# A change to a kernel

A Trainium2 kernel in raw Bass. Each change is traced through the code before it is run; then its result is given, and at the end why.

## The inputs

From the reference program:

~~~python
kernel_name = 'mk_cond_seq_d2_seqx_r8_93f5f1'
~~~

The reference program's inputs, by name, type and shape:

~~~text
x: float32 [32, 128, 128]
cond_2048: float32 [32, 256]
mask_BxS_ik0: int32 [32, 128]
mask_BxSx1_fk1: float32 [32, 128, 1]
L0_cond_norm_scale: float32 [128]
L0_cond_norm_bias: float32 [128]
L0_cond_Wq: float32 [128, 128]
L0_cond_bq: float32 [128]
L0_cond_Wk: float32 [128, 128]
L0_cond_bk: float32 [128]
L0_cond_Wv: float32 [128, 128]
L0_cond_bv: float32 [128]
L0_cond_film_emb_W: float32 [256, 256]
L0_cond_film_emb_b: float32 [256]
L0_cond_film_norm_scale: float32 [128]
L0_cond_film_norm_bias: float32 [128]
L0_cond_film_out_W: float32 [128, 128]
L0_cond_film_out_b: float32 [128]
L1_cond_ln_w: float32 [128]
L1_cond_ln_b: float32 [128]
L1_cond_Wq: float32 [128, 128]
L1_cond_bq: float32 [128]
L1_cond_Wk: float32 [128, 128]
L1_cond_bk: float32 [128]
L1_cond_Wv: float32 [128, 128]
L1_cond_bv: float32 [128]
L1_cond_W_emb: float32 [256, 256]
L1_cond_b_emb: float32 [256]
L1_cond_ln2_w: float32 [128]
L1_cond_ln2_b: float32 [128]
L1_cond_W_out: float32 [128, 128]
L1_cond_b_out: float32 [128]
~~~

## The kernel

This version passes the check below. Parts that the changes do not touch are left out, as marked.

~~~python
from contextlib import ExitStack
import concourse.bass as bass
from concourse import mybir
F32 = mybir.dt.float32
F16 = mybir.dt.float16
BF16 = mybir.dt.bfloat16
I32 = mybir.dt.int32
ALU = mybir.AluOpType
ACT = mybir.ActivationFunctionType
AX = mybir.AxisListType
NSEQ, T, D, E = 32, 128, 128, 256
HEADS = (16, 8)
G = 4
SPL = NSEQ // G
NSTEP = 2 * SPL
EPS = 1e-5
Q, K, V, O = range(4)
NV = 10
V_G1, V_B1, V_BS, V_BT, V_G2, V_B2 = range(4, NV)
def cond_attention(nc, x, cond, mask0, mask1, vectors, weights, emb_w, out):
    ctx = ExitStack()
    with ctx:
        def sb(name, shape, dt=F32):
            return ctx.enter_context(nc.sbuf_tensor(name, shape, dt))
        def two(name, shape, dt=F32):
            return [sb(f"{name}{p}", shape, dt) for p in (0, 1)]
        def sem(name):
            return ctx.enter_context(nc.semaphore(name))
        ident = sb("ident", [128, 128])
# ... lines 30 to 39 left out
        w_lo = sb("w_lo", [128, 2, 3, 128], F16)
        w_emb = sb("w_emb", [128, 2, 2, 256])
        vec_rows = sb("vec_rows", [2 * NV, 128])
        vec_cols = sb("vec_cols", [128, 2 * NV])
        bias_row = sb("bias_row", [1, 2, 512])
        shift_rep = sb("shift_rep", [128, 2, 4])
        bias_hi = sb("bias_hi", [4, 2, 512], F16)
        bias_lo = sb("bias_lo", [4, 2, 512], F16)
        bias_part = sb("bias_part", [4, 2, 512], F16)
        bias2 = sb("bias2", [4, 2, 4, 128], F16)
        k_rows = sb("k_rows", [4, 2, 128], F16)
        ones_34 = sb("ones_34", [4, 1])
        mask_rows = sb("mask_rows", [4, NSTEP * G * T], BF16)
        bq_col = sb("bq_col", [128, 2])
        cond_sb = sb("cond_sb", [NSEQ, E])
        cond_half = sb("cond_half", [NSEQ, E])
        cond_tanh = sb("cond_tanh", [NSEQ, E])
        cond_silu = sb("cond_silu", [NSEQ, E])
        cond_t = sb("cond_t", [128, 2, NSEQ])
# ... lines 59 to 61 left out
        n_valid = sb("n_valid", [NSEQ, 3])
        valid0 = sb("valid0", [NSEQ, T])
        mterm1 = sb("mterm1", [NSEQ, T])
        mparts = sb("mparts", [NSEQ, 3, T], BF16)
        valid = sb("valid", [128, 2 * NSEQ])
        film_1s = sb("film_1s", [128, 2 * NSEQ])
        film_2s = sb("film_2s", [128, 2 * NSEQ])
# ... lines 69 to 72 left out
        x_now = two("x_now", [128, G, 128])
        x_sums = two("x_sums", [128, G, 6])
        x_stat = two("x_stat", [128, G, 2])
        x_adj = two("x_adj", [128, 2, G])
# ... lines 77 to 92 left out
        y_sb = two("y_sb", [128, 512])
        y_sums = two("y_sums", [128, G, 6])
        y_stat = two("y_stat", [128, G, 2])
# ... lines 96 to 101 left out
        bank = [ctx.enter_context(nc.psum_tensor(f"bank{b}", [128, 512], F32)) for b in range(8)]
        b_xt, b_q, b_k, b_v, b_kv, b_y0, b_y1, b_out = bank
        b_y = (b_y0, b_y1)
        x_copied = [sem(f"x_copied{i}") for i in (0, 1)]
        x_in = [sem(f"x_in{i}") for i in range(4)]
        x_now_in = [sem(f"x_now_in{i}") for i in (0, 1)]
        w_in = [sem(f"w_in{l}") for l in (0, 1)]
        vec_in, emb_in, cond_in, mask_in, brow_in, mrow_in = (
            sem(n) for n in ("vec_in", "emb_in", "cond_in", "mask_in", "brow_in", "mrow_in"))
# ... lines 111 to 113 left out
        R = {n: sem("r_" + n) for n in setup.split()}
        RL = {n: [sem(f"r_{n}{l}") for l in (0, 1)]
# ... lines 116 to 118 left out
        S = {n: sem("s_" + n) for n in names.split()}
        AHEAD = {n: 1 for n in "ekt ek kv at y qrsum ynorm ysums ystat yadj".split()}
        AHEAD.update({n: 2 for n in "yrstd z zt u th h out res".split()})
        def wait(eng, name, value):
            if isinstance(value, int) and value <= 0:
                return
            eng.wait_ge(S[name], value + AHEAD.get(name, 0))
        def wait_apart(eng, *pairs):
            on_register = [(name, eng.lower_val(value + AHEAD.get(name, 0))) for name, value in pairs
                           if not isinstance(value, int)]
            for name, value in pairs:
                if isinstance(value, int):
                    wait(eng, name, value)
            if on_register:
                eng.wait_ge(R["ones"], 1)
            for name, value in on_register:
                eng.wait_ge(S[name], value)
        def bodies(eng, body, late_setup=None):
            def single(t):
                body(t, t // 2, t % 2, *[(s // SPL if 0 <= s < NSTEP else None) for s in (t + 1, t, t - 1, t - 2)])
            single(0)
            if late_setup is not None:
                late_setup()
            single(1)
            with eng.Fori(0, SPL // 2 - 1) as pair:
                for j in (0, 1):
                    body(pair * 2 + (2 + j), pair + 1, j, 0, 0, 0, 0)
            for t in (SPL, SPL + 1):
                single(t)
            with eng.Fori(0, SPL // 2 - 2) as pair:
                for j in (0, 1):
                    body(pair * 2 + (SPL + 2 + j), pair + (SPL // 2 + 1), j, 1, 1, 1, 1)
            for t in range(NSTEP - 2, NSTEP + 2):
                single(t)
        def cols(t, n):
            return bass.ds(t * n, n)
        def one(i):
            return slice(i * 128, (i + 1) * 128)
        def flat(ap):
            return ap.rearrange("p b d -> p (b d)")
        def by_seq(ap):
            return ap.rearrange("p (b d) -> p b d", b=G)
        block = ctx.enter_context(nc.Block())
        @block.sync
        def _(sp):
            def load_x(dst, g, n, s):
                sp.dma_start(dst, x[g * G:(g + n) * G].rearrange("b t d -> t b d")).then_inc(s, 16)
            load_x(x_now[0][:, :, :], 0, 1, x_now_in[0])
            sp.dma_start(w_raw[:, 0], weights[:, 0]).then_inc(w_in[0], 16)
            load_x(x_now[1][:, :, :], 1, 1, x_now_in[1])
            for name, n in AHEAD.items():
                sp.sem_inc(S[name], n)
            for i in range(3):
                load_x(xs[:, i * G:(i + 1) * G, :], i, 1, x_in[i])
            sp.dma_start(w_raw[:, 1], weights[:, 1]).then_inc(w_in[1], 16)
            load_x(xs[:, 3 * G:NSEQ, :], 3, SPL - 3, x_in[3])
            def copy(s, p, *written):
                wait_apart(sp, ("xsums", s - 1), ("xnorm", s - 1), *written)
                sp.dma_start(x_now[p][:, :, :], xs[:, cols(s, G), :]).then_inc(x_copied[p], 16)
            for i in (2, 3):
                sp.wait_ge(x_in[i], 16)
                copy(i, i % 2)
            with sp.Fori(0, SPL // 2 - 2) as pair:
                for j in (0, 1):
                    copy(pair * 2 + (4 + j), j)
            with sp.Fori(0, SPL // 2) as pair:
                for j in (0, 1):
                    copy(pair * 2 + (SPL + j), j, ("res", pair * 2 + (1 + j)))
            with sp.Fori(0, SPL // 2) as pair:
                for j in (0, 1):
                    wait_apart(sp, ("res", pair * 2 + (SPL + 1 + j)))
                    sp.dma_start(out[bass.ds((pair * 2 + j) * G, G)].rearrange("b t d -> t b d"),
                                 xs[:, cols(pair * 2 + (SPL + j), G), :]).then_inc(S["dout"], 16)
            sp.wait_ge(S["dout"], 16 * SPL)
        @block.gpsimd
        def _(pool):
            made = [0]
            def step(ins):
                made[0] += 1
                ins.then_inc(R["pool_link"], 1)
                pool.wait_ge(R["pool_link"], made[0])
# ... lines 200 to 204 left out
            nc.gpsimd.tensor_copy(ident16[:], ident[:]).then_inc(R["ident"], 1)
            def shapes(l):
                h, dh = HEADS[l], 128 // HEADS[l]
                step(nc.gpsimd.affine_select(out=head_of[l][:], in_=ones[:, 0:h], pattern=[[-dh, h]], base=0,
                                             channel_multiplier=1, compare_op=ALU.is_ge, fill=0.0))
                step(nc.gpsimd.affine_select(out=head_of[l][:], in_=head_of[l][:], pattern=[[dh, h]], base=dh - 1,
                                             channel_multiplier=-1, compare_op=ALU.is_ge, fill=0.0))
                step(nc.gpsimd.affine_select(out=spread[l][:], in_=ones[0:G * h, :], pattern=[[1, 512]], base=0,
                                             channel_multiplier=-dh, compare_op=ALU.is_ge, fill=0.0))
                step(nc.gpsimd.affine_select(out=spread[l][:], in_=spread[l][:], pattern=[[-1, 512]], base=dh - 1,
                                             channel_multiplier=dh, compare_op=ALU.is_ge, fill=0.0))
                step(nc.gpsimd.tensor_copy(same_head[l][:, :].rearrange("c (h e) -> c h e", h=h),
                                           head_of[l][:, :].unsqueeze(2).broadcast_to([128, h, dh])))
                step(nc.gpsimd.tensor_copy(attn[l][0][:, :, 128:128 + h],
                                           head_of[l][:, :].unsqueeze(1).broadcast_to([128, G, h])))
                nc.gpsimd.tensor_copy(attn[l][1][:, :, 128:128 + h],
                                      head_of[l][:, :].unsqueeze(1).broadcast_to([128, G, h])
                                      ).then_inc(R[f"shapes{l}"], 1)
            def rstd(name, adj, rstd_, s):
                wait(pool, name + "adj", s + 1)
                nc.gpsimd.tensor_tensor(rstd_[:, :], adj[:, 1, :], neg_half[:, :], ALU.pow).then_inc(
                    S[name + "rstd"], 1)
            def norm(name, src, adj, rstd_, dst, s, done, *free):
                wait_apart(pool, (name + "rstd", s + 1), *free)
                for i in range(G):
                    last = nc.gpsimd.tensor_scalar(dst[:, i, :], src[:, i, :], adj[:, 0, i:i + 1], rstd_[:, i:i + 1],
                                                   ALU.add, ALU.mult)
                last.then_inc(S[done], 1)
            rstd("x", x_adj[0], x_rstd[0], 0)
            norm("x", x_now[0], x_adj[0], x_rstd[0], xn[0], 0, "xnorm")
            shapes(0)
            def body(t, m, p, n, a, b, c):
                q = 1 - p
                if c is not None:
                    rstd("y", y_adj[p], y_rstd[p], t - 2)
                    norm("y", by_seq(y_sb[p][:, :]), y_adj[p], y_rstd[p], yn[p], t - 2, "z",
                         ("zt", t - 3 if isinstance(t, int) else t - 2))
                if n is not None:
                    rstd("x", x_adj[q], x_rstd[q], t + 1)
                    norm("x", x_now[q], x_adj[q], x_rstd[q], xn[q], t + 1, "xnorm", ("xt", t))
                if a is not None:
                    wait_apart(pool, ("krsum", t + 1), ("ekt", t - 1))
                    for i in range(G):
                        last = nc.gpsimd.tensor_scalar(ekn_t[p][:, one(i)], ek_t[p][:, one(i)],
                                                       k_rsum[p][:, i:i + 1], 1.0, ALU.mult, ALU.mult)
                    last.then_inc(S["ekn"], 1)
            bodies(pool, body, lambda: shapes(1))
        @block.vector
        def _(dve):
            made = [0]
            def step(ins):
                made[0] += 1
                ins.then_inc(R["dve_link"], 1)
                dve.wait_ge(R["dve_link"], made[0])
            def stats(name, src, sums, stat, s, between=None):
                for i in range(G):
                    last = nc.vector.bn_stats(sums[:, i, :], src(i))
                last.then_inc(S[name + "sums"], 1)
                if between is not None:
                    between()
                wait_apart(dve, (name + "sums", s + 1))
                for i in range(G):
                    last = nc.vector.bn_aggr(stat[:, i, :], sums[:, i, :])
                last.then_inc(S[name + "stat"], 1)
            def vec(l, v):
                return vec_cols[:, l * NV + v:l * NV + v + 1]
            def weights_of(l):
                dve.wait_ge(R["ones"], 1)
                dve.wait_ge(w_in[l], 16)
                nc.vector.tensor_scalar(w_gain[:, l], w_raw[:, l, 0:3], vec(l, V_G1), 1.0, ALU.mult,
                                        ALU.mult).then_inc(RL["w_gain"][l], 1)
                nc.vector.tensor_scalar(shift_rep[:, l, :], ones[:, 0:4], vec(l, V_B1), 1.0, ALU.mult,
                                        ALU.mult).then_inc(RL["shift"][l], 1)
                dve.wait_ge(RL["w_hi"][l], 1)
                nc.vector.tensor_tensor(w_lo[:, l], w_gain[:, l], w_hi[:, l], ALU.subtract).then_inc(RL["w_lo"][l], 1)
            def biases_of(l, ps, ps_bq):
                dve.wait_ge(RL["bias_ps"][l], 1)
                step(nc.vector.tensor_copy(bias_hi[:, l], ps[0:4, :]))
                nc.vector.tensor_tensor(bias_lo[:, l], ps[0:4, :], bias_hi[:, l], ALU.subtract)
                step(nc.vector.tensor_scalar(bias_part[:, l], bias_hi[:, l], ident[0:4, 0:1], 1.0, ALU.mult, ALU.mult))
                step(nc.vector.scalar_tensor_tensor(out=bias2[:, l].rearrange("r n d -> r (n d)"), in0=bias_lo[:, l],
                                                    scalar=ident[0:4, 1:2], in1=bias_part[:, l], op0=ALU.mult,
                                                    op1=ALU.add))
                nc.vector.tensor_scalar(k_rows[:, l], bias2[:, l, K], ones_34[:, 0:1], 1.0, ALU.add, ALU.mult)
                nc.vector.tensor_tensor(bq_col[:, l:l + 1], ps_bq, vec(l, Q), ALU.add).then_inc(RL["biases"][l], 1)
            nc.vector.memset(ones16[:, :], 1.0).then_inc(R["ones16"], 1)
            nc.vector.memset(mask_rows[:, :], 1.0).then_inc(R["mask_ones"], 1)
            dve.wait_ge(R["cols_ps"], 1)
            nc.vector.tensor_copy(vec_cols[:, :], b_xt[:, 0:2 * NV]).then_inc(R["cols"], 1)
            dve.wait_ge(x_now_in[0], 16)
            stats("x", lambda i: x_now[0][:, i, :], x_sums[0], x_stat[0], 0)
            dve.wait_ge(R["cols"], 1)
            weights_of(0)
            dve.wait_ge(mask_in, 32)
            nc.vector.tensor_scalar(mparts[:, 0, :], mask0_i[:, :], 1, -3.0e38, ALU.is_equal, ALU.mult)
            nc.vector.tensor_scalar(mterm1[:, :], mask1_f[:, :], -1.0, 1.0, ALU.mult, ALU.add)
            step(nc.vector.tensor_scalar(valid_raw[:, :], mask0_i[:, :], 1, 1.0, ALU.not_equal, ALU.mult))
            nc.vector.tensor_scalar(mparts[:, 1, :], mterm1[:, :], -999424.0, 1.0, ALU.mult, ALU.mult)
            nc.vector.tensor_scalar(mparts[:, 2, :], mterm1[:, :], -576.0, 1.0, ALU.mult,
                                    ALU.mult).then_inc(R["mask_parts"], 1)
            step(nc.vector.tensor_reduce(n_valid[:, 0:1], valid_raw[:, :], AX.X, ALU.add))
            step(nc.vector.reciprocal(n_valid[:, 1:2], n_valid[:, 0:1]))
            step(nc.vector.tensor_scalar(n_valid[:, 2:3], n_valid[:, 1:2], 0.0, 1.0, ALU.mult, ALU.mult))
            nc.vector.tensor_scalar(valid0[:, :], valid_raw[:, :], n_valid[:, 2:3], None, ALU.add
                                    ).then_inc(R["valid0"], 1)
            dve.wait_ge(R["ident"], 1)
            nc.vector.tensor_tensor(ones_34[:, :], ident[0:4, 2:3], ident[0:4, 3:4], ALU.add)
            biases_of(0, b_q, b_v[:, 0:1])
            dve.wait_ge(R["valid_ps"], 1)
            nc.vector.tensor_copy(valid[:, :], b_kv[:, 0:2 * NSEQ]).then_inc(R["valid_cols"], 1)
            def late_setup():
                weights_of(1)
                dve.wait_ge(cond_in, 16)
                nc.vector.tensor_scalar(cond_half[:, :], cond_sb[:, :], 0.5, 1.0, ALU.mult, ALU.mult
                                        ).then_inc(R["cond_half"], 1)
                biases_of(1, b_kv, b_y1[:, 0:1])
                dve.wait_ge(R["cond_tanh"], 1)
                nc.vector.scalar_tensor_tensor(out=cond_silu[:, :], in0=cond_tanh[:, :], scalar=1.0,
                                               in1=cond_half[:, :], op0=ALU.add, op1=ALU.mult
                                               ).then_inc(R["cond_silu"], 1)
                dve.wait_ge(R["cond_ps"], 1)
                nc.vector.tensor_copy(cond_t[:, :, :], b_out[:, 0:64].rearrange("c (k b) -> c k b", k=2)
                                      ).then_inc(R["cond_cols"], 1)
                dve.wait_ge(R["film_ps"], 1)
                for l in (0, 1):
                    film = slice(l * NSEQ, (l + 1) * NSEQ)
                    sc, sh = b_y0[:, l * 64:l * 64 + 32], b_y0[:, l * 64 + 32:l * 64 + 64]
                    step(nc.vector.tensor_scalar(film_1s[:, film], sc, vec(l, V_BS), 1.0, ALU.add, ALU.add))
                    nc.vector.tensor_scalar(film_a[:, film], film_1s[:, film], vec(l, V_G2), 0.5, ALU.mult, ALU.mult)
                    step(nc.vector.tensor_scalar(film_2s[:, film], film_1s[:, film], vec(l, V_B2), 1.0,
                                                 ALU.mult, ALU.mult))
                    step(nc.vector.scalar_tensor_tensor(out=film_3s[:, film], in0=sh, scalar=vec(l, V_BT),
                                                        in1=film_2s[:, film], op0=ALU.add, op1=ALU.add))
                    last = nc.vector.tensor_scalar(film_b[:, film], film_3s[:, film], 0.5, 1.0, ALU.mult, ALU.mult)
                last.then_inc(R["film"], 1)
            def body(t, m, p, n, a, b, c):
                q = 1 - p
                if n is not None:
                    if isinstance(t, int) and t == 0:
                        dve.wait_ge(x_now_in[1], 16)
                    else:
                        dve.wait_ge(x_copied[q], (m + p) * 16)
                    if not (isinstance(t, int) and t == 0):
                        wait(dve, "xadj", t)
                    stats("x", lambda i: x_now[q][:, i, :], x_sums[q], x_stat[q], t + 1)
                if a is not None:
                    wait(dve, "xh", t + 1)
                    wait(dve, "qc", t - 1)
                    nc.vector.tensor_tensor(xl_t[p][:, :], b_xt[:, :], xh_t[p][:, :], ALU.subtract
                                            ).then_inc(S["xl"], 1)
                if b is not None:
                    wait(dve, "kv", t)
                    wait(dve, "y", t - 2 if isinstance(t, int) else t - 1)
                    nc.vector.tensor_tensor(attn[b][q][:, :, 0:128], by_seq(b_kv[:, :]),
                                            same_head[b][:, :].unsqueeze(1).broadcast_to([128, G, 128]),
                                            ALU.mult).then_inc(S["at"], 1)
                if a is not None:
                    h = HEADS[a]
# ... lines 363 to 369 left out
                    wait(dve, "qmaxt", t + 1)
                    nc.vector.tensor_copy(q_nmax_t[p][0:G * h, :], b_q[0:G * h, 0:64].bitcast(F16)
                                          ).then_inc(S["qmaxT"], 1)
                def k_reciprocal():
                    wait(dve, "kexp", t + 1)
                    wait(dve, "ekn", t - 1)
                    nc.vector.reciprocal(k_rsum[p][:, :], k_sum[p][:, :]).then_inc(S["krsum"], 1)
                if b is not None:
# ... lines 378 to 391 left out
                            q_rsum[q][:, 2 * e:2 * e + 2, 0:hb].unsqueeze(3).broadcast_to([128, 2, hb, 128 // hb]),
                            ALU.mult)
                    last.then_inc(S["ynorm"], 1)
                    wait(dve, "ynorm", t)
                    wait(dve, "yadj", t - 2 if isinstance(t, int) else t - 1)
                    stats("y", lambda i: y_sb[q][:, one(i)], y_sums[q], y_stat[q], t - 1,
                          k_reciprocal if a is not None else None)
                elif a is not None:
                    k_reciprocal()
                if c is not None:
                    wait(dve, "th", t - 1)
                    wait(dve, "out", t - 3 if isinstance(t, int) else t - 2)
                    nc.vector.scalar_tensor_tensor(out=h_t[p][:, :], in0=tanh_t[p][:, :], scalar=1.0,
                                                   in1=u_t[p][:, :], op0=ALU.add, op1=ALU.mult).then_inc(S["h"], 1)
                    wait(dve, "out", t - 1)
                    if isinstance(t, int) and t in (2, 3, 4):
                        dve.wait_ge(x_in[t - 2], 16)
                    nc.vector.tensor_tensor(flat(xs[:, cols(t + (SPL - 2 if c == 0 else -2), G), :]), b_out[:, :],
                                            flat(xs[:, cols(t - 2, G), :]), ALU.add).then_inc(S["res"], 1)
            bodies(dve, body, late_setup)
        @block.scalar
        def _(act):
            act.dma_start(vec_rows[:, :], vectors.rearrange("l v d -> (l v) d")).then_inc(vec_in, 16)
            act.dma_start(mask0_i[:, :], mask0).then_inc(mask_in, 16)
            act.dma_start(mask1_f[:, :], mask1.rearrange("b t one -> b (t one)")).then_inc(mask_in, 16)
            act.dma_start(bias_row[0:1], vectors[:, 0:4, :].rearrange("l v d -> l (v d)").unsqueeze(0)
                          ).then_inc(brow_in, 16)
            act.dma_start(cond_sb[:, :], cond).then_inc(cond_in, 16)
            act.dma_start(w_emb[:, :, :, :], emb_w).then_inc(emb_in, 16)
            def adjust(name, stat, adj, s):
                wait(act, name + "stat", s + 1)
                nc.scalar.activation(adj[:, 1, :], stat[:, :, 1], ACT.Copy, bias=EPS)
                nc.scalar.activation(adj[:, 0, :], stat[:, :, 0], ACT.Copy, scale=-1.0).then_inc(S[name + "adj"], 1)
            def high_parts(l):
                act.wait_ge(RL["w_gain"][l], 1)
                nc.scalar.copy(w_hi[:, l], w_gain[:, l]).then_inc(RL["w_hi"][l], 1)
            adjust("x", x_stat[0], x_adj[0], 0)
            high_parts(0)
            act.wait_ge(R["mask_parts"], 1)
            act.wait_ge(R["mask_ones"], 1)
            n = NSEQ * T
            act.dma_start(mask_rows[2:3, 0:n], mparts[:, 0, :]).then_inc(mrow_in, 16)
            act.dma_start(mask_rows[2:3, n:2 * n], mparts[:, 1, :]).then_inc(mrow_in, 16)
            act.dma_start(mask_rows[3:4, n:2 * n], mparts[:, 2, :]).then_inc(mrow_in, 16)
            act.wait_ge(R["valid_cols"], 1)
            act.wait_ge(RL["biases"][0], 1)
            def late_setup():
                high_parts(1)
                act.wait_ge(R["cond_half"], 1)
                nc.scalar.activation(cond_tanh[:, :], cond_half[:, :], ACT.Tanh).then_inc(R["cond_tanh"], 1)
                act.wait_ge(RL["biases"][1], 1)
                act.wait_ge(R["film"], 1)
            def body(t, m, p, n, a, b, c):
                q = 1 - p
                if b is not None:
                    wait(act, "ekt", t)
                    wait(act, "kv", t - 2 if isinstance(t, int) else t - 1)
                    nc.scalar.copy(ek[q][:, :], b_k[:, :]).then_inc(S["ek"], 1)
                if n is not None:
                    adjust("x", x_stat[q], x_adj[q], t + 1)
                if a is not None:
                    wait(act, "xt", t + 1)
                    wait(act, "qc", t - 1)
                    nc.scalar.copy(xh_t[p][:, :], b_xt[:, :]).then_inc(S["xh"], 1)
                if c is not None:
                    wait(act, "zt", t - 1)
                    wait(act, "h", t - 3 if isinstance(t, int) else t - 2)
                    for i in range(G):
                        col = (t - 2) * G + i
                        last = nc.scalar.activation(u_t[p][:, one(i)], b_out[:, one(i)],
                                                    ACT.Identity, bias=film_b[:, bass.ds(col, 1)],
                                                    scale=film_a[:, bass.ds(col, 1)])
                    last.then_inc(S["u"], 1)
                if a is not None:
                    wait(act, "kmax", t + 1)
                    wait(act, "ekn", t - 1)
                    for i in range(G):
                        last = nc.scalar.activation(ek_t[p][:, one(i)], b_k[:, one(i)],
                                                    ACT.Exp, bias=k_nmax[p][:, i:i + 1],
                                                    accum_out=k_sum[p][:, i:i + 1])
                    last.then_inc(S["kexp"], 1)
                if c is not None:
                    wait(act, "u", t - 1)
                    nc.scalar.activation(tanh_t[p][:, :], u_t[p][:, :], ACT.Tanh).then_inc(S["th"], 1)
                if a is not None:
                    wait(act, "v", t + 1)
                    wait(act, "kv", t - 1)
                    for i in range(G):
                        last = nc.scalar.activation(v_sb[p][:, one(i)], b_v[:, one(i)],
                                                    ACT.Copy, scale=valid[:, bass.ds(t * G + i, 1)])
                    last.then_inc(S["vs"], 1)
                    wait(act, "qc", t + 1)
                    wait(act, "y", t - 1)
                    nc.scalar.activation(eq_t[p][:, :], b_q[:, :], ACT.Exp, bias=bq_col[:, a:a + 1]
                                         ).then_inc(S["eq"], 1)
                if b is not None:
                    adjust("y", y_stat[q], y_adj[q], t - 1)
            bodies(act, body, late_setup)
        @block.tensor
        def _(pe):
            mm = nc.tensor.matmul
            def bias_products(l, ps, ps_bq):
                pe.wait_ge(brow_in, 16)
                pe.wait_ge(w_in[l], 16)
                pe.wait_ge(RL["shift"][l], 1)
                mm(ps[0:4, :], ones[0:1, 0:4], bias_row[0:1, l], start=True, stop=False)
                mm(ps[0:4, 0:384], shift_rep[:, l, :], w_raw[:, l, 0:3].rearrange("c n d -> c (n d)"),
                   start=False, stop=True)
                mm(ps_bq, w_raw[:, l, Q], shift_rep[:, l, 0:1], start=True, stop=True).then_inc(RL["bias_ps"][l], 1)
            pe.wait_ge(R["ident"], 1)
            pe.wait_ge(vec_in, 16)
            nc.tensor.transpose(b_xt[:, 0:2 * NV], vec_rows[:, :], ident[0:2 * NV, 0:2 * NV]).then_inc(R["cols_ps"], 1)
            bias_products(0, b_q, b_v[:, 0:1])
            pe.wait_ge(R["valid0"], 1)
            nc.tensor.transpose(b_kv[:, 0:32], valid0[:, :], ident[0:32, 0:32])
            nc.tensor.transpose(b_kv[:, 32:64], mask1_f[:, :], ident[0:32, 0:32]).then_inc(R["valid_ps"], 1)
            pe.wait_ge(R["cols"], 1)
            pe.wait_ge(RL["biases"][0], 1)
            pe.wait_ge(RL["w_lo"][0], 1)
            pe.wait_ge(R["shapes0"], 1)
            pe.wait_ge(R["ones16"], 1)
            pe.wait_ge(mrow_in, 48)
            def late_setup():
                bias_products(1, b_kv, b_y1[:, 0:1])
                pe.wait_ge(R["cond_silu"], 1)
                for k in (0, 1):
                    last = nc.tensor.transpose(b_out[:, 32 * k:32 + 32 * k], cond_silu[:, 128 * k:128 * k + 128],
                                               ident[0:32, 0:32])
                last.then_inc(R["cond_ps"], 1)
                pe.wait_ge(R["cond_cols"], 1)
                pe.wait_ge(emb_in, 16)
                for l in (0, 1):
                    for part in (0, 1):
                        o = l * 64 + part * 32
                        for k in (0, 1):
                            last = mm(b_y0[:, o:o + 32], w_emb[:, l, k, part * 128:part * 128 + 128], cond_t[:, k, :],
                                      start=(k == 0), stop=(k == 1))
                last.then_inc(R["film_ps"], 1)
                pe.wait_ge(R["film"], 1)
                pe.wait_ge(RL["biases"][1], 1)
                pe.wait_ge(RL["w_lo"][1], 1)
                pe.wait_ge(R["shapes1"], 1)
            def add_bias(ps, l, n, stop=False):
                mm(by_seq(ps[:, :]), ones16[:, :], bias2[0:2, l, n].unsqueeze(1).broadcast_to([2, G, 128]),
                   start=True, stop=stop)
            def body(t, m, p, n, a, b, c):
                q = 1 - p
                if b is not None:
                    wait(pe, "ekn", t)
# ... lines 541 to 572 left out
                if a is not None:
# ... lines 574 to 576 left out
                    mm(b_k[:, :], wl[:, K], xh_t[p][:, :], start=False, stop=False)
                    wait(pe, "xl", t + 1)
                    mm(b_k[:, :], wh[:, K], xl_t[p][:, :], start=False, stop=True).then_inc(S["k"], 1)
                if b is not None:
                    w = 128 + HEADS[b]
                    wait(pe, "at", t)
                    wait(pe, "eq", t)
# ... lines 584 to 589 left out
                if a is not None:
# ... lines 591 to 595 left out
                        mm(b_v[:, one(i)], xh_t[p][:, one(i)], wl[:, V], start=False, stop=False)
                        last = mm(b_v[:, one(i)], xl_t[p][:, one(i)], wh[:, V], start=False, stop=(i == G - 1))
                    last.then_inc(S["v"], 1)
                    wait_apart(pe, ("qmax", t + 1))
                    nc.tensor.transpose(b_q[0:G * h, 0:64].bitcast(F16), q_nmax[p][:, 0:G * h], ident16[:, :]
                                        ).then_inc(S["qmaxt"], 1)
                    wait(pe, "qmaxT", t + 1)
# ... lines 603 to 606 left out
                        last = mm(b_q[:, one(i)], spread[a][:, one(i)], q_nmax_t[p][0:G * h, :], start=False,
                                  stop=(i == G - 1))
                    last.then_inc(S["qc"], 1)
                if c is not None:
                    wait(pe, "u", t - 1)
                    wait(pe, "h", t - 1)
                    add_bias(b_out, c, O)
                    for i in range(G):
                        last = mm(b_out[:, one(i)], h_t[p][:, one(i)], w_raw[:, c, O], start=False, stop=(i == G - 1))
                    last.then_inc(S["out"], 1)
            bodies(pe, body, late_setup)
_VECTORS = [["bq", "bk", "bv", "film_out_b", "norm_scale", "norm_bias", "film_emb_b", "film_norm_scale",
             "film_norm_bias"],
            ["bq", "bk", "bv", "b_out", "ln_w", "ln_b", "b_emb", "ln2_w", "ln2_b"]]
_WEIGHTS = [["Wq", "Wk", "Wv", "film_out_W"], ["Wq", "Wk", "Wv", "W_out"]]
_EMB = ["film_emb_W", "W_emb"]
def kernel(**inputs):
# ... lines 624 to 626 left out
    def of(l, name):
        return _np.asarray(inputs[f"L{l}_cond_{name}"])
# ... lines 629 to 639 left out
    for name, value in given.items():
        a = _np.ascontiguousarray(value)
        arrays[f"in_{name}_dram"] = a
        aps[name] = nc.dram_tensor(f"in_{name}_dram", a.shape, mybir.dt.from_np(a.dtype), kind="ExternalInput").ap()
    out = nc.dram_tensor("out_0_dram", (NSEQ, T, D), F32, kind="ExternalOutput").ap()
# ... lines 645 to 649 left out
~~~

## The check

Each version is built for the chip and then run in the instruction-level simulator with its race detector on. The run must end, and the outputs must be finite and agree with the reference within bounds. A version can fail by a data race, a semaphore race, a deadlock, NaN or inf, wrong values, a read of memory that it has not written, or a refusal by the build. The simulator fills memory that was never written with NaN and refuses most reads of bytes that still belong to an earlier tile.

## Change 1, to the kernel above

~~~diff
--- before.py
+++ after.py
@@ -44,10 +44,10 @@
         bias_row = sb("bias_row", [1, 2, 512])
         shift_rep = sb("shift_rep", [128, 2, 4])
         bias_hi = sb("bias_hi", [4, 2, 512], F16)
-        bias_lo = sb("bias_lo", [4, 2, 512], F16)
         bias_part = sb("bias_part", [4, 2, 512], F16)
         bias2 = sb("bias2", [4, 2, 4, 128], F16)
         k_rows = sb("k_rows", [4, 2, 128], F16)
+        plus_minus = sb("plus_minus", [4, 1])
         ones_34 = sb("ones_34", [4, 1])
         mask_rows = sb("mask_rows", [4, NSTEP * G * T], BF16)
         bq_col = sb("bq_col", [128, 2])
@@ -62,7 +62,8 @@
         n_valid = sb("n_valid", [NSEQ, 3])
         valid0 = sb("valid0", [NSEQ, T])
         mterm1 = sb("mterm1", [NSEQ, T])
-        mparts = sb("mparts", [NSEQ, 3, T], BF16)
+        mparts = sb("mparts", [NSEQ, 4, T], BF16)
+        ones_rows = sb("ones_rows", [2 * NSEQ, 2, T], BF16)
         valid = sb("valid", [128, 2 * NSEQ])
         film_1s = sb("film_1s", [128, 2 * NSEQ])
         film_2s = sb("film_2s", [128, 2 * NSEQ])
@@ -133,12 +134,11 @@
                 eng.wait_ge(R["ones"], 1)
             for name, value in on_register:
                 eng.wait_ge(S[name], value)
-        def bodies(eng, body, late_setup=None):
-            def single(t):
-                body(t, t // 2, t % 2, *[(s // SPL if 0 <= s < NSTEP else None) for s in (t + 1, t, t - 1, t - 2)])
-            single(0)
-            if late_setup is not None:
-                late_setup()
+        def bodies(eng, body, extra):
+            def single(t, extra=None):
+                body(t, t // 2, t % 2, *[(s // SPL if 0 <= s < NSTEP else None) for s in (t + 1, t, t - 1, t - 2)],
+                     extra=extra or (lambda point: None))
+            single(0, extra)
             single(1)
             with eng.Fori(0, SPL // 2 - 1) as pair:
                 for j in (0, 1):
@@ -166,6 +166,9 @@
             load_x(x_now[0][:, :, :], 0, 1, x_now_in[0])
             sp.dma_start(w_raw[:, 0], weights[:, 0]).then_inc(w_in[0], 16)
             load_x(x_now[1][:, :, :], 1, 1, x_now_in[1])
+            sp.wait_ge(R["mask_ones"], 1)
+            for j in (0, 1):
+                sp.dma_start(mask_rows[j:j + 1, :], ones_rows[:, j, :]).then_inc(mrow_in, 16)
             for name, n in AHEAD.items():
                 sp.sem_inc(S[name], n)
             for i in range(3):
@@ -233,7 +236,7 @@
             rstd("x", x_adj[0], x_rstd[0], 0)
             norm("x", x_now[0], x_adj[0], x_rstd[0], xn[0], 0, "xnorm")
             shapes(0)
-            def body(t, m, p, n, a, b, c):
+            def body(t, m, p, n, a, b, c, extra=lambda point: None):
                 q = 1 - p
                 if c is not None:
                     rstd("y", y_adj[p], y_rstd[p], t - 2)
@@ -248,7 +251,8 @@
                         last = nc.gpsimd.tensor_scalar(ekn_t[p][:, one(i)], ek_t[p][:, one(i)],
                                                        k_rsum[p][:, i:i + 1], 1.0, ALU.mult, ALU.mult)
                     last.then_inc(S["ekn"], 1)
-            bodies(pool, body, lambda: shapes(1))
+                extra(0)
+            bodies(pool, body, lambda point: shapes(1))
         @block.vector
         def _(dve):
             made = [0]
@@ -256,12 +260,10 @@
                 made[0] += 1
                 ins.then_inc(R["dve_link"], 1)
                 dve.wait_ge(R["dve_link"], made[0])
-            def stats(name, src, sums, stat, s, between=None):
+            def stats(name, src, sums, stat, s):
                 for i in range(G):
                     last = nc.vector.bn_stats(sums[:, i, :], src(i))
                 last.then_inc(S[name + "sums"], 1)
-                if between is not None:
-                    between()
                 wait_apart(dve, (name + "sums", s + 1))
                 for i in range(G):
                     last = nc.vector.bn_aggr(stat[:, i, :], sums[:, i, :])
@@ -275,32 +277,34 @@
                                         ALU.mult).then_inc(RL["w_gain"][l], 1)
                 nc.vector.tensor_scalar(shift_rep[:, l, :], ones[:, 0:4], vec(l, V_B1), 1.0, ALU.mult,
                                         ALU.mult).then_inc(RL["shift"][l], 1)
+            def low_parts(l):
                 dve.wait_ge(RL["w_hi"][l], 1)
                 nc.vector.tensor_tensor(w_lo[:, l], w_gain[:, l], w_hi[:, l], ALU.subtract).then_inc(RL["w_lo"][l], 1)
             def biases_of(l, ps, ps_bq):
                 dve.wait_ge(RL["bias_ps"][l], 1)
                 step(nc.vector.tensor_copy(bias_hi[:, l], ps[0:4, :]))
-                nc.vector.tensor_tensor(bias_lo[:, l], ps[0:4, :], bias_hi[:, l], ALU.subtract)
-                step(nc.vector.tensor_scalar(bias_part[:, l], bias_hi[:, l], ident[0:4, 0:1], 1.0, ALU.mult, ALU.mult))
-                step(nc.vector.scalar_tensor_tensor(out=bias2[:, l].rearrange("r n d -> r (n d)"), in0=bias_lo[:, l],
+                step(nc.vector.tensor_scalar(bias_part[:, l], bias_hi[:, l], plus_minus[:, 0:1], 1.0, ALU.mult,
+                                             ALU.mult))
+                step(nc.vector.scalar_tensor_tensor(out=bias2[:, l].rearrange("r n d -> r (n d)"), in0=ps[0:4, :],
                                                     scalar=ident[0:4, 1:2], in1=bias_part[:, l], op0=ALU.mult,
                                                     op1=ALU.add))
                 nc.vector.tensor_scalar(k_rows[:, l], bias2[:, l, K], ones_34[:, 0:1], 1.0, ALU.add, ALU.mult)
                 nc.vector.tensor_tensor(bq_col[:, l:l + 1], ps_bq, vec(l, Q), ALU.add).then_inc(RL["biases"][l], 1)
             nc.vector.memset(ones16[:, :], 1.0).then_inc(R["ones16"], 1)
-            nc.vector.memset(mask_rows[:, :], 1.0).then_inc(R["mask_ones"], 1)
+            nc.vector.memset(ones_rows[:, :, :], 1.0).then_inc(R["mask_ones"], 1)
+            nc.vector.memset(mparts[:, 1, :], 0.0)
             dve.wait_ge(R["cols_ps"], 1)
             nc.vector.tensor_copy(vec_cols[:, :], b_xt[:, 0:2 * NV]).then_inc(R["cols"], 1)
+            dve.wait_ge(R["cols"], 1)
+            weights_of(0)
             dve.wait_ge(x_now_in[0], 16)
             stats("x", lambda i: x_now[0][:, i, :], x_sums[0], x_stat[0], 0)
-            dve.wait_ge(R["cols"], 1)
-            weights_of(0)
             dve.wait_ge(mask_in, 32)
             nc.vector.tensor_scalar(mparts[:, 0, :], mask0_i[:, :], 1, -3.0e38, ALU.is_equal, ALU.mult)
             nc.vector.tensor_scalar(mterm1[:, :], mask1_f[:, :], -1.0, 1.0, ALU.mult, ALU.add)
             step(nc.vector.tensor_scalar(valid_raw[:, :], mask0_i[:, :], 1, 1.0, ALU.not_equal, ALU.mult))
-            nc.vector.tensor_scalar(mparts[:, 1, :], mterm1[:, :], -999424.0, 1.0, ALU.mult, ALU.mult)
-            nc.vector.tensor_scalar(mparts[:, 2, :], mterm1[:, :], -576.0, 1.0, ALU.mult,
+            nc.vector.tensor_scalar(mparts[:, 2, :], mterm1[:, :], -999424.0, 1.0, ALU.mult, ALU.mult)
+            nc.vector.tensor_scalar(mparts[:, 3, :], mterm1[:, :], -576.0, 1.0, ALU.mult,
                                     ALU.mult).then_inc(R["mask_parts"], 1)
             step(nc.vector.tensor_reduce(n_valid[:, 0:1], valid_raw[:, :], AX.X, ALU.add))
             step(nc.vector.reciprocal(n_valid[:, 1:2], n_valid[:, 0:1]))
@@ -309,22 +313,32 @@
                                     ).then_inc(R["valid0"], 1)
             dve.wait_ge(R["ident"], 1)
             nc.vector.tensor_tensor(ones_34[:, :], ident[0:4, 2:3], ident[0:4, 3:4], ALU.add)
+            step(nc.vector.tensor_tensor(plus_minus[:, :], ident[0:4, 0:1], ident[0:4, 1:2], ALU.subtract))
             biases_of(0, b_q, b_v[:, 0:1])
+            low_parts(0)
             dve.wait_ge(R["valid_ps"], 1)
             nc.vector.tensor_copy(valid[:, :], b_kv[:, 0:2 * NSEQ]).then_inc(R["valid_cols"], 1)
-            def late_setup():
-                weights_of(1)
-                dve.wait_ge(cond_in, 16)
-                nc.vector.tensor_scalar(cond_half[:, :], cond_sb[:, :], 0.5, 1.0, ALU.mult, ALU.mult
-                                        ).then_inc(R["cond_half"], 1)
-                biases_of(1, b_kv, b_y1[:, 0:1])
-                dve.wait_ge(R["cond_tanh"], 1)
-                nc.vector.scalar_tensor_tensor(out=cond_silu[:, :], in0=cond_tanh[:, :], scalar=1.0,
-                                               in1=cond_half[:, :], op0=ALU.add, op1=ALU.mult
-                                               ).then_inc(R["cond_silu"], 1)
-                dve.wait_ge(R["cond_ps"], 1)
-                nc.vector.tensor_copy(cond_t[:, :, :], b_out[:, 0:64].rearrange("c (k b) -> c k b", k=2)
-                                      ).then_inc(R["cond_cols"], 1)
+            dve.wait_ge(x_now_in[1], 16)
+            stats("x", lambda i: x_now[1][:, i, :], x_sums[1], x_stat[1], 1)
+            def extra_setup(point):
+                if point == 0:
+                    dve.wait_ge(cond_in, 16)
+                    nc.vector.tensor_scalar(cond_half[:, :], cond_sb[:, :], 0.5, 1.0, ALU.mult, ALU.mult
+                                            ).then_inc(R["cond_half"], 1)
+                    weights_of(1)
+                elif point == 1:
+                    dve.wait_ge(R["cond_tanh"], 1)
+                    nc.vector.scalar_tensor_tensor(out=cond_silu[:, :], in0=cond_tanh[:, :], scalar=1.0,
+                                                   in1=cond_half[:, :], op0=ALU.add, op1=ALU.mult
+                                                   ).then_inc(R["cond_silu"], 1)
+                    low_parts(1)
+                    dve.wait_ge(R["cond_ps"], 1)
+                    nc.vector.tensor_copy(cond_t[:, :, :], b_out[:, 0:64].rearrange("c (k b) -> c k b", k=2)
+                                          ).then_inc(R["cond_cols"], 1)
+                else:
+                    biases_of(1, b_kv, b_y1[:, 0:1])
+                    film_columns()
+            def film_columns():
                 dve.wait_ge(R["film_ps"], 1)
                 for l in (0, 1):
                     film = slice(l * NSEQ, (l + 1) * NSEQ)
@@ -337,21 +351,14 @@
                                                         in1=film_2s[:, film], op0=ALU.add, op1=ALU.add))
                     last = nc.vector.tensor_scalar(film_b[:, film], film_3s[:, film], 0.5, 1.0, ALU.mult, ALU.mult)
                 last.then_inc(R["film"], 1)
-            def body(t, m, p, n, a, b, c):
+            def body(t, m, p, n, a, b, c, extra=lambda point: None):
                 q = 1 - p
-                if n is not None:
-                    if isinstance(t, int) and t == 0:
-                        dve.wait_ge(x_now_in[1], 16)
-                    else:
-                        dve.wait_ge(x_copied[q], (m + p) * 16)
-                    if not (isinstance(t, int) and t == 0):
-                        wait(dve, "xadj", t)
-                    stats("x", lambda i: x_now[q][:, i, :], x_sums[q], x_stat[q], t + 1)
                 if a is not None:
                     wait(dve, "xh", t + 1)
                     wait(dve, "qc", t - 1)
                     nc.vector.tensor_tensor(xl_t[p][:, :], b_xt[:, :], xh_t[p][:, :], ALU.subtract
                                             ).then_inc(S["xl"], 1)
+                extra(0)
                 if b is not None:
                     wait(dve, "kv", t)
                     wait(dve, "y", t - 2 if isinstance(t, int) else t - 1)
@@ -370,6 +377,7 @@
                     wait(dve, "qmaxt", t + 1)
                     nc.vector.tensor_copy(q_nmax_t[p][0:G * h, :], b_q[0:G * h, 0:64].bitcast(F16)
                                           ).then_inc(S["qmaxT"], 1)
+                extra(1)
                 def k_reciprocal():
                     wait(dve, "kexp", t + 1)
                     wait(dve, "ekn", t - 1)
@@ -392,10 +400,11 @@
                             q_rsum[q][:, 2 * e:2 * e + 2, 0:hb].unsqueeze(3).broadcast_to([128, 2, hb, 128 // hb]),
                             ALU.mult)
                     last.then_inc(S["ynorm"], 1)
+                    if a is not None:
+                        k_reciprocal()
                     wait(dve, "ynorm", t)
                     wait(dve, "yadj", t - 2 if isinstance(t, int) else t - 1)
-                    stats("y", lambda i: y_sb[q][:, one(i)], y_sums[q], y_stat[q], t - 1,
-                          k_reciprocal if a is not None else None)
+                    stats("y", lambda i: y_sb[q][:, one(i)], y_sums[q], y_stat[q], t - 1)
                 elif a is not None:
                     k_reciprocal()
                 if c is not None:
@@ -403,12 +412,18 @@
                     wait(dve, "out", t - 3 if isinstance(t, int) else t - 2)
                     nc.vector.scalar_tensor_tensor(out=h_t[p][:, :], in0=tanh_t[p][:, :], scalar=1.0,
                                                    in1=u_t[p][:, :], op0=ALU.add, op1=ALU.mult).then_inc(S["h"], 1)
+                if not isinstance(t, int) or t + 2 < NSTEP:
+                    dve.wait_ge(x_copied[p], (m + 1) * 16)
+                    wait(dve, "xadj", t + 1)
+                    stats("x", lambda i: x_now[p][:, i, :], x_sums[p], x_stat[p], t + 2)
+                extra(2)
+                if c is not None:
                     wait(dve, "out", t - 1)
                     if isinstance(t, int) and t in (2, 3, 4):
                         dve.wait_ge(x_in[t - 2], 16)
                     nc.vector.tensor_tensor(flat(xs[:, cols(t + (SPL - 2 if c == 0 else -2), G), :]), b_out[:, :],
                                             flat(xs[:, cols(t - 2, G), :]), ALU.add).then_inc(S["res"], 1)
-            bodies(dve, body, late_setup)
+            bodies(dve, body, extra_setup)
         @block.scalar
         def _(act):
             act.dma_start(vec_rows[:, :], vectors.rearrange("l v d -> (l v) d")).then_inc(vec_in, 16)
@@ -425,34 +440,36 @@
             def high_parts(l):
                 act.wait_ge(RL["w_gain"][l], 1)
                 nc.scalar.copy(w_hi[:, l], w_gain[:, l]).then_inc(RL["w_hi"][l], 1)
+            high_parts(0)
             adjust("x", x_stat[0], x_adj[0], 0)
-            high_parts(0)
             act.wait_ge(R["mask_parts"], 1)
-            act.wait_ge(R["mask_ones"], 1)
-            n = NSEQ * T
-            act.dma_start(mask_rows[2:3, 0:n], mparts[:, 0, :]).then_inc(mrow_in, 16)
-            act.dma_start(mask_rows[2:3, n:2 * n], mparts[:, 1, :]).then_inc(mrow_in, 16)
-            act.dma_start(mask_rows[3:4, n:2 * n], mparts[:, 2, :]).then_inc(mrow_in, 16)
+            for l in (0, 1):
+                for j in (0, 1):
+                    act.dma_start(mask_rows[2 + j:3 + j, l * NSEQ * T:(l + 1) * NSEQ * T], mparts[:, 2 * l + j, :]
+                                  ).then_inc(mrow_in, 16)
             act.wait_ge(R["valid_cols"], 1)
             act.wait_ge(RL["biases"][0], 1)
-            def late_setup():
-                high_parts(1)
-                act.wait_ge(R["cond_half"], 1)
-                nc.scalar.activation(cond_tanh[:, :], cond_half[:, :], ACT.Tanh).then_inc(R["cond_tanh"], 1)
-                act.wait_ge(RL["biases"][1], 1)
-                act.wait_ge(R["film"], 1)
-            def body(t, m, p, n, a, b, c):
+            def extra_setup(point):
+                if point == 0:
+                    act.wait_ge(R["cond_half"], 1)
+                    nc.scalar.activation(cond_tanh[:, :], cond_half[:, :], ACT.Tanh).then_inc(R["cond_tanh"], 1)
+                    high_parts(1)
+                else:
+                    act.wait_ge(RL["biases"][1], 1)
+                    act.wait_ge(R["film"], 1)
+            def body(t, m, p, n, a, b, c, extra=lambda point: None):
                 q = 1 - p
+                if n is not None:
+                    adjust("x", x_stat[q], x_adj[q], t + 1)
                 if b is not None:
                     wait(act, "ekt", t)
                     wait(act, "kv", t - 2 if isinstance(t, int) else t - 1)
                     nc.scalar.copy(ek[q][:, :], b_k[:, :]).then_inc(S["ek"], 1)
-                if n is not None:
-                    adjust("x", x_stat[q], x_adj[q], t + 1)
                 if a is not None:
                     wait(act, "xt", t + 1)
                     wait(act, "qc", t - 1)
                     nc.scalar.copy(xh_t[p][:, :], b_xt[:, :]).then_inc(S["xh"], 1)
+                extra(0)
                 if c is not None:
                     wait(act, "zt", t - 1)
                     wait(act, "h", t - 3 if isinstance(t, int) else t - 2)
@@ -486,7 +503,8 @@
                                          ).then_inc(S["eq"], 1)
                 if b is not None:
                     adjust("y", y_stat[q], y_adj[q], t - 1)
-            bodies(act, body, late_setup)
+                extra(1)
+            bodies(act, body, extra_setup)
         @block.tensor
         def _(pe):
             mm = nc.tensor.matmul
@@ -510,31 +528,34 @@
             pe.wait_ge(RL["w_lo"][0], 1)
             pe.wait_ge(R["shapes0"], 1)
             pe.wait_ge(R["ones16"], 1)
-            pe.wait_ge(mrow_in, 48)
-            def late_setup():
-                bias_products(1, b_kv, b_y1[:, 0:1])
-                pe.wait_ge(R["cond_silu"], 1)
-                for k in (0, 1):
-                    last = nc.tensor.transpose(b_out[:, 32 * k:32 + 32 * k], cond_silu[:, 128 * k:128 * k + 128],
-                                               ident[0:32, 0:32])
-                last.then_inc(R["cond_ps"], 1)
-                pe.wait_ge(R["cond_cols"], 1)
-                pe.wait_ge(emb_in, 16)
-                for l in (0, 1):
-                    for part in (0, 1):
-                        o = l * 64 + part * 32
-                        for k in (0, 1):
-                            last = mm(b_y0[:, o:o + 32], w_emb[:, l, k, part * 128:part * 128 + 128], cond_t[:, k, :],
-                                      start=(k == 0), stop=(k == 1))
-                last.then_inc(R["film_ps"], 1)
-                pe.wait_ge(R["film"], 1)
-                pe.wait_ge(RL["biases"][1], 1)
-                pe.wait_ge(RL["w_lo"][1], 1)
-                pe.wait_ge(R["shapes1"], 1)
+            pe.wait_ge(mrow_in, 96)
+            def extra_setup(point):
+                if point == 0:
+                    bias_products(1, b_kv, b_y1[:, 0:1])
+                elif point == 1:
+                    pe.wait_ge(R["cond_silu"], 1)
+                    for k in (0, 1):
+                        last = nc.tensor.transpose(b_out[:, 32 * k:32 + 32 * k], cond_silu[:, 128 * k:128 * k + 128],
+                                                   ident[0:32, 0:32])
+                    last.then_inc(R["cond_ps"], 1)
+                else:
+                    pe.wait_ge(R["cond_cols"], 1)
+                    pe.wait_ge(emb_in, 16)
+                    for l in (0, 1):
+                        for part in (0, 1):
+                            o = l * 64 + part * 32
+                            for k in (0, 1):
+                                last = mm(b_y0[:, o:o + 32], w_emb[:, l, k, part * 128:part * 128 + 128],
+                                          cond_t[:, k, :], start=(k == 0), stop=(k == 1))
+                    last.then_inc(R["film_ps"], 1)
+                    pe.wait_ge(R["film"], 1)
+                    pe.wait_ge(RL["biases"][1], 1)
+                    pe.wait_ge(RL["w_lo"][1], 1)
+                    pe.wait_ge(R["shapes1"], 1)
             def add_bias(ps, l, n, stop=False):
                 mm(by_seq(ps[:, :]), ones16[:, :], bias2[0:2, l, n].unsqueeze(1).broadcast_to([2, G, 128]),
                    start=True, stop=stop)
-            def body(t, m, p, n, a, b, c):
+            def body(t, m, p, n, a, b, c, extra=lambda point: None):
                 q = 1 - p
                 if b is not None:
                     wait(pe, "ekn", t)
@@ -577,6 +598,7 @@
                     mm(b_k[:, :], wl[:, K], xh_t[p][:, :], start=False, stop=False)
                     wait(pe, "xl", t + 1)
                     mm(b_k[:, :], wh[:, K], xl_t[p][:, :], start=False, stop=True).then_inc(S["k"], 1)
+                extra(0)
                 if b is not None:
                     w = 128 + HEADS[b]
                     wait(pe, "at", t)
@@ -596,6 +618,7 @@
                         mm(b_v[:, one(i)], xh_t[p][:, one(i)], wl[:, V], start=False, stop=False)
                         last = mm(b_v[:, one(i)], xl_t[p][:, one(i)], wh[:, V], start=False, stop=(i == G - 1))
                     last.then_inc(S["v"], 1)
+                    extra(1)
                     wait_apart(pe, ("qmax", t + 1))
                     nc.tensor.transpose(b_q[0:G * h, 0:64].bitcast(F16), q_nmax[p][:, 0:G * h], ident16[:, :]
                                         ).then_inc(S["qmaxt"], 1)
@@ -607,6 +630,7 @@
                         last = mm(b_q[:, one(i)], spread[a][:, one(i)], q_nmax_t[p][0:G * h, :], start=False,
                                   stop=(i == G - 1))
                     last.then_inc(S["qc"], 1)
+                extra(2)
                 if c is not None:
                     wait(pe, "u", t - 1)
                     wait(pe, "h", t - 1)
@@ -614,7 +638,7 @@
                     for i in range(G):
                         last = mm(b_out[:, one(i)], h_t[p][:, one(i)], w_raw[:, c, O], start=False, stop=(i == G - 1))
                     last.then_inc(S["out"], 1)
-            bodies(pe, body, late_setup)
+            bodies(pe, body, extra_setup)
 _VECTORS = [["bq", "bk", "bv", "film_out_b", "norm_scale", "norm_bias", "film_emb_b", "film_norm_scale",
              "film_norm_bias"],
             ["bq", "bk", "bv", "b_out", "ln_w", "ln_b", "b_emb", "ln2_w", "ln2_b"]]
~~~

### Trace

1. Hunks in order.
 - Buffers: `bias_lo` goes; `plus_minus [4,1]`, `ones_rows [64,2,128]` and a fourth `mparts` slot come.
 - `bodies`: setup runs inside body 0 through `extra(point)` instead of between bodies 0 and 1.
 - SP: waits `mask_ones`, then two DMAs fill `mask_rows` rows 0 and 1.
 - Pool: `extra(0)` at body end runs `shapes(1)`.
 - DVE: `between` dropped; `low_parts` split from `weights_of`; `biases_of` reworked; mask slots renumbered; stats for step 1 in setup, then stats for t+2 in body t; extras 0, 1, 2.
 - ACT: `high_parts(0)` first, four mask DMAs, `adjust("x")` at body top, extras 0 and 1.
 - PE: `mrow_in` 96; extras 0 (bias products in `b_kv`, `b_y1`), 1 (cond transposes in `b_out`), 2 (FiLM in `b_y0`).

2. Space: per partition `bias_lo` frees 2*512*2 = 2048 bytes; `ones_rows` takes 512, `mparts` 256 more, `plus_minus` 4. The total falls.

3. Mask rows. Are all [4, 8192] bytes written before PE reads them? SP writes rows 0 and 1 in full (64*128 = 8192 elements each). ACT writes row 2+j over l*4096 to (l+1)*4096 for all four pairs. That is 6 DMAs of 16, and `pe.wait_ge(mrow_in, 96)` needs them all. Row 3 of layer 0 changes from 1.0 to 0.0; `k_rows` row 3 is 1, so this drops a constant added equally to every key position, which the softmax over positions cancels. Slot 1 is cleared early by `memset(mparts[:, 1, :], 0.0)`; a completed `step` on the DVE's in-order queue lies between it and the `mask_parts` increment that ACT waits on. Coverage is complete.

4. Biases. `plus_minus` is (1,-1,0,0). Row 0 of `bias2` is hi, row 1 is `ps*1 - hi`, rows 2 and 3 are 0. Same values as before. The `scalar_tensor_tensor` has one PSUM tensor input (`ps`) and one SBUF input, which the Trainium skill's PSUM page allows (at most one tensor input from PSUM on VectorE). `plus_minus` is written under `step` before `biases_of(0)`. Sound.

5. Stats two steps ahead. Body t reads `x_now[p]` for s = t+2 after `x_copied[p]` reaches (m+1)*16: t=0 needs 16 (copy 2), t=5 needs 48 (copies 3, 5, 7), t=13 needs 112 (copies 3 to 15 odd). Those counts match SP's copies. `xadj` at t+1 means ACT has read step t from `x_stat[p]`. Copy s waits `xsums` and `xnorm` at s-1, so step s-2 is consumed before it is overwritten. Stats total 2 + 14 = 16. Could copy t+2 depend on a later DVE action? It needs Pool's norm of step t, made in Pool body t-1, and in the second half `res` of step t-6, made in DVE body t-4. No circle here.

6. SP's new wait: `mask_ones` comes from DVE's second memset, before any DVE wait, so SP proceeds to its increments, `w_in[1]` and the rest.

7. Setup on the engines. ACT `high_parts(0)` waits `w_gain` of layer 0, which DVE now makes before stats 0. DVE `low_parts(0)` waits `w_hi`, which ACT makes first. `biases_of(0)` waits `bias_ps` from PE, which needs only `brow_in`, `w_in[0]`, `shift`. `valid_ps` needs `valid0`, already made. All engines can reach body 0.

8. Body 0, point 0. Here t=0, a=0, b=c=None. DVE makes `xl`, then `cond_half`, then `w_gain` and `shift` of layer 1. ACT, after `xh`, waits `cond_half` and makes `cond_tanh` and `w_hi`. PE, after waiting `xl` at 1, issues the last K product, then `bias_products(1, b_kv, b_y1[:, 0:1])`. Could that overwrite `b_kv` before DVE copied `valid`? PE has waited on `xl` and `shift` of layer 1, which DVE raises after that copy. Ordered.

9. Body 0, point 1. Does each side's wait precede the other's signal?
 - PE, inside `if a is not None`, after `last.then_inc(S["v"], 1)`, runs `extra(1)`: `pe.wait_ge(R["cond_silu"], 1)`. Only after that come `wait_apart(pe, ("qmax", t + 1))` and the transpose with `.then_inc(S["qmaxt"], 1)`.
 - DVE runs `wait(dve, "qmaxt", t + 1)`, the copy into `q_nmax_t`, and only then `extra(1)`, whose `scalar_tensor_tensor` carries `.then_inc(R["cond_silu"], 1)`.
 
 At t=0 the DVE waits for `qmaxt` at 1. `qmaxt` is not a key of `AHEAD`, so SP adds nothing to it and `wait` does not add to or skip the value 1. The only printed increment is PE's transpose, behind the `cond_silu` wait.

10. Can `cond_silu` come from elsewhere? Its one printed increment is the DVE's in `extra_setup(1)`; DVE's point 0 makes only `cond_half` and the layer-1 weights. Can PE run past its wait? The wait stands in PE's own instruction stream, so later PE instructions in that stream follow it. PE waits for DVE and DVE waits for PE: a circle independent of timing. In the earlier version both pieces ran in `late_setup`, after all of body 0, so `qmaxt` had been raised first. Lines 363 to 369 and 591 to 606 are partly left out; the printed signal and wait lines already close the circle.

11. Remaining places. PE point 2 waits `film` and `biases` of layer 1, which DVE point 2 makes after `film_ps`; DVE stats for step 2 before that need copy 2, hence Pool's norm 0, already made in setup. ACT's point 1 at body end waits the same signals. No further circle appears, but these lines are never reached. No unordered access was found ahead of the stop.

12. Weighing: the circle at body 0, between PE on `cond_silu` and DVE on `qmaxt`, is met on every schedule, and nothing before it was found faulty. The forecast is that the engines stop for ever in body 0.

Verdict before the run: it deadlocks (chance of passing: 3 in 100).

### Result

The version deadlocked.

~~~text
DeadlockException: Deadlock detected!
simulate(): machine quiescent with 43 timeline(s) still parked — deadlock:
  core 0 I-100: parked on SemWait { wait: SyncWait { sync_type: semaphore, id: 151, ant_name: Some("s_xsums"), wait_mode: sem_ge_reg, wait_value: None, wait_reg: Some("SP_tmp_96") }, receive_overhead_ns: 0 }
  core 0 I-1245: parked on SemWait { wait: SyncWait { sync_type: semaphore, id: 163, ant_name: Some("s_qc"), wait_mode: sem_ge_imm, wait_value: Some(1), wait_reg: None }, receive_overhead_ns: 8 }
  core 0 I-1889: parked on SemWait { wait: SyncWait { sync_type: semaphore, id: 127, ant_name: Some("r_cond_silu"), wait_mode: sem_ge_imm, wait_value: Some(1), wait_reg: None }, receive_overhead_ns: 29 }
[cut]
~~~

## Trying a fix

Steps 9 and 10 found it: the message's r_cond_silu wait at 1 is PE's point 1, and s_qc at 1 fits ACT behind it; the DVE's line is cut. PE must raise qmaxt and qc first, so its point 1 moves below qc, matching the DVE's order.

~~~diff
--- before.py
+++ after.py
@@ -619,5 +619,4 @@
                         last = mm(b_v[:, one(i)], xl_t[p][:, one(i)], wh[:, V], start=False, stop=(i == G - 1))
                     last.then_inc(S["v"], 1)
-                    extra(1)
                     wait_apart(pe, ("qmax", t + 1))
                     nc.tensor.transpose(b_q[0:G * h, 0:64].bitcast(F16), q_nmax[p][:, 0:G * h], ident16[:, :]
@@ -631,4 +630,5 @@
                                   stop=(i == G - 1))
                     last.then_inc(S["qc"], 1)
+                extra(1)
                 extra(2)
                 if c is not None:
~~~

PE now raises qmaxt without the DVE's point 1, receives qmaxT and raises qc; the DVE then makes cond_silu, and cond_ps and cond_cols follow in the same order on both engines. b_out has no other printed user in body 0. Counts and space stay unchanged. The remaining risk is a race or wrong value in the reordered stats or masks that the deadlock hid; the printed counts show none. Chance of passing: 88 in 100.

The patched version passed the check.

The run confirms that raising `qmaxt` ahead of the PE's `cond_silu` wait cures the deadlock, in the simulator only (no chip run). "PE must raise qmaxt and qc first" is false as to `qc`: by the printed lines point 1 could also stand right after the `qmaxt` transpose. The patch gives up the cond transposes' place between V and `qmax`, and keeps the rest. No hunk was proven alone.

## Why change 1 failed

The deciding rule comes from the code: each engine's waits stand in its own stream, so an increment behind a wait cannot release that wait. Before the change, `late_setup` ran between bodies 0 and 1 on both engines, which kept the setup signals apart from those of body 0. A chip would hang as well; the Trainium skill's hang-debugging page lists unsatisfiable semaphore waits as a usual cause (not run).

The trace in hindsight. The forecast was right, and steps 9 and 10 decided it.

Step 7 is false in "which needs only `brow_in`, `w_in[0]`, `shift`": the PE's stream also passes `pe.wait_ge(R["ident"], 1)` and `pe.wait_ge(vec_in, 16)` first, so five waits precede that increment.

Step 11 is false in "which DVE point 2 makes after `film_ps`" as regards the biases: `biases_of(1, b_kv, b_y1[:, 0:1])` stands before `film_columns()`, which holds the `film_ps` wait; only `film` follows it.

Step 3 misnames a unit in "all [4, 8192] bytes": `mask_rows` is BF16 with 8192 elements a row, so these are elements, as its own "8192 elements each" has it.

None of these touches the finding. Step 3's softmax argument rests on left-out uses of `mask_rows`. The patched version shows that the new mask rows, the stats two steps ahead and the reworked biases pass the check together.

To carry over. When setup is moved from between loop bodies into the middle of one, check that a signal awaited at an insertion point is not raised behind a wait that needs, directly or through other engines, something the waiting engine issues only after that point.
